# A change to a kernel

A Trainium2 kernel in raw Bass. Each change is traced through the code before it is run; then its result is given, and at the end why.

## The inputs

From the reference program:

~~~python
kernel_name = 'mk_decoder_preln_d2_seqx_r4_db0a2b'
~~~

The reference program's inputs, by name, type and shape:

~~~text
x: float32 [16, 112, 256]
ctx_1024: float32 [16, 375, 256]
mask_Bx1xSxS2_if1: int32 [16, 1, 112, 375]
mask_Bx1xSxS2_bk0: bool [16, 1, 112, 375]
L0_attn_qkv_w: float32 [3072, 256]
L0_attn_z_w: float32 [1024, 256]
L0_attn_b_w: float32 [8, 256]
L0_attn_a_w: float32 [8, 256]
L0_attn_conv_w: float32 [3072, 1, 4]
L0_attn_dt_bias: float32 [8]
L0_attn_A_log: float32 [8]
L0_attn_norm_w: float32 [128]
L0_attn_out_w: float32 [256, 1024]
L0_xattn_Wv: float32 [256, 256]
L0_xattn_Wk: float32 [256, 256]
L0_xattn_Wq: float32 [256, 256]
L0_xattn_Wo: float32 [256, 256]
L0_xattn_bo: float32 [256]
L0_ffn_gate_w: float32 [8, 256]
L0_ffn_gate_b: float32 [8]
L0_ffn_expert_w: float32 [8, 256, 256]
L0_ffn_expert_b: float32 [8, 256]
L1_attn_Wq: float32 [256, 256]
L1_attn_Wk: float32 [256, 256]
L1_attn_Wv: float32 [256, 256]
L1_xattn_Wq: float32 [256, 256]
L1_xattn_bq: float32 [256]
L1_xattn_Wk: float32 [256, 256]
L1_xattn_bk: float32 [256]
L1_xattn_Wv: float32 [256, 256]
L1_xattn_bv: float32 [256]
L1_xattn_Wo: float32 [256, 256]
L1_xattn_bo: float32 [256]
L1_ffn_w1_w: float32 [1024, 256]
L1_ffn_w1_s: float32 [1024]
L1_ffn_w2_w: float32 [1024, 256]
L1_ffn_w2_s: float32 [1024]
L1_ffn_h1_w: float32 [1024, 1024]
L1_ffn_h1_s: float32 [1024]
L1_ffn_h2_w: float32 [1024, 1024]
L1_ffn_h2_s: float32 [1024]
L1_ffn_w3_w: float32 [256, 1024]
L1_ffn_w3_s: float32 [256]
~~~

## The kernel

This version passes the check below. Parts that the changes do not touch are left out, as marked.

~~~python
from contextlib import ExitStack
import numpy as np
import concourse.bass as bass
from concourse import mybir
F32 = mybir.dt.float32
BF16 = mybir.dt.bfloat16
I32 = mybir.dt.int32
U8 = mybir.dt.uint8
ACT = mybir.ActivationFunctionType
ALU = mybir.AluOpType
AXX = mybir.AxisListType.X
B, T, D = 16, 112, 256
# ... lines 13 to 33 left out
NEAR, MID, FAR = PAIR, 2 * PAIR, 3 * PAIR
# ... lines 35 to 45 left out
nd_w0 nd_w1 ni_in c_in tri td_w pair_in pair off_w dn_in0 dn_in1 M_ps M R_ps R Y1 A Y2 less Y3 R_sum O squares o_var o_rstd On oT gated out gdn_x
# ... lines 47 to 65 left out
def memory(nc, ctx):
# ... lines 67 to 133 left out
    k.M = [four(w) for w in (k.big_a[0:T, 4, 0:G * FAR], spare[:, 2 * G * DK:2 * G * DK + G * FAR])]
    k.R = [p3(k.big_a[0:T, 6, :]), p3(k.big_b[0:T, 7, :])]
    at = 2 * G * DK + G * FAR
    k.A, k.A_less = four(spare[:, at:at + G * MID]), four(spare[:, at + G * MID:at + G * FAR])
# ... lines 138 to 198 left out
    first = (list(flat[0].values()) + [w for name, w in flat[1].items() if name != "o"]
# ... lines 200 to 367 left out
def is_unit(u):
    return 0 <= u < UNITS
def head_due(u, left):
    return (u + left) // NG if is_unit(u + left) and (u + left) % NG == 0 else None
# ... lines 372 to 447 left out
def gdn_pe(pe, k, s):
# ... lines 449 to 479 left out
    def values(f, slot):
        h, g = f // NG, f % NG
        if slot == 6:
            pe.wait_ge(s[f"vz_w{h % 2}"], 16 * (h // 2 + 1))
            if f:
                pe.wait_ge(s["W0"], f)
            else:
                pe.wait_ge(s["ba_in"], 1)
            project(k.vz_w[h % 2][:, V_], k.gdn_xT[:, g], 3, "proj_vz")
        elif slot == 8:
            if is_late(f - 1):
                pe.wait_ge(s["N0"], UNITS)
                pe.wait_ge(s["sz"], f)
            elif f >= 2:
                pe.wait_ge(s["gdn_x"], f - 1)
            project(k.vz_w[h % 2][:, Z_], k.gdn_xT[:, g], gate_z_bank(f), "proj_vz")
        elif slot == 13:
            pe.wait_ge(s["conv_v"], nth(f, 3, 2))
            for j, c in enumerate(PER_SEQ):
                ins = pe.transpose(ps[0:T, 3, j * DK:(j + 1) * DK], k.vT[:, c], k.ident[:, :])
            ins.then_inc(s["vtok"], 1)
    def solve(u, part):
        h, g = u // NG, u % NG
        M, R = k.M[u % 2], k.R[u % 2]
        if part == "M":
            pe.wait_ge(s["N0"], u + 1)
            pe.wait_ge(s[f"dn_in{h % 2}"], 192 * (h // 2 + 1))
            if is_late(u):
                pe.wait_ge(s["QG"], UNITS)
                pe.wait_ge(s["M"], u)
            elif u:
                pe.wait_ge(s["R_sum"], u)
            for j, c in enumerate(PER_SEQ):
                ins = pe.matmul(ps[0:T, matrix_bank(u), j * FAR:(j + 1) * FAR], k.N0[u % RINGS][:, c],
                                k.Dn[h % 2][:, g * G + j, 0:FAR], start=True, stop=True)
            ins.then_inc(s["M_ps"], 1)
        elif part == "R":
            pe.wait_ge(s["QG"], max(u + 1, AHEAD))
            if u:
                pe.wait_ge(s["R"], u)
            for j, c in enumerate(PER_SEQ):
                ins = pe.matmul(ps[0:T, 7, c], k.Dn[h % 2][:, g * G + j, :], k.QG[u % RINGS][:, c], start=True, stop=True)
            ins.then_inc(s["R_ps"], 1)
        elif part == "Y1":
            pe.wait_ge(s["M"], u + 1)
            pe.wait_ge(s["R"], u + 1)
            for j in range(G):
                ins = pe.matmul(ps[0:FAR, 5, j * FAR:(j + 1) * FAR], M[:, j, :], R[:, j, NEAR:], start=(j == 0), stop=True,
                                skip_group_check=True)
            ins.then_inc(s["Y1"], 1)
        elif part == "Y2":
            pe.wait_ge(s["A"], u + 1)
            for j in range(G):
                ins = pe.matmul(ps[0:MID, 5, j * FAR + NEAR:(j + 1) * FAR], M[0:FAR, j, 0:MID], k.A[0:FAR, j, :],
                                start=False, stop=True, skip_group_check=True)
            ins.then_inc(s["Y2"], 1)
        elif part == "Y3":
            pe.wait_ge(s["less"], u + 1)
            for j in range(G):
                ins = pe.matmul(ps[0:NEAR, 5, j * FAR + MID:(j + 1) * FAR], M[0:FAR, j, 0:NEAR], k.A_less[0:FAR, j, :],
                                start=False, stop=True, skip_group_check=True)
            ins.then_inc(s["Y3"], 1)
    def out_of(u):
# ... lines 543 to 546 left out
        for j in range(G):
            ins = pe.matmul(ps[0:T, 6, j * DK:(j + 1) * DK], k.R[u % 2][:, j, :], k.W0[u % 2][:, j * DK:(j + 1) * DK],
                            start=True, stop=True)
        ins.then_inc(s["O"], 1)
    def tail(u, slot):
        if slot == 2:
            pe.wait_ge(s["On"], u + 1)
            pe.wait_ge(s["sz"], min(u + 2, UNITS))
            if is_late(u):
                pe.wait_ge(s["gdn_x"], u)
            for j in range(G):
                ins = pe.transpose(ps[:, 4, j * T:(j + 1) * T], k.On[:, j * DK:(j + 1) * DK], k.ident[0:T, 0:T])
            ins.then_inc(s["oT"], 1)
        elif slot == 4:
            pe.wait_ge(s["gated"], u + 1)
            if u:
                pe.wait_ge(s["gdn_x"], u)
            else:
                pe.wait_ge(s["w_first"], W_FIRST)
            for j in range(G):
                ins = pe.matmul(ps[0:T, out_banks(u)[j // 2], (j % 2) * D:(j % 2 + 1) * D], k.oT[:, j * T:(j + 1) * T],
                                k.gdn_out_w[:, u // NG, :], start=True, stop=True)
                if u == UNITS - 1 and j == 1:
                    ins.then_inc(s["out"], 1)
            ins.then_inc(s["out"], 1)
    pe.wait_ge(s["c_ident"], 16)
    start_pe_turn(pe, k, s, 0)
    start_pe_gates(pe, k, s, 0)
    start_pe_turn(pe, k, s, 1)
    start_pe_tokens(pe, k, s, 0)
    start_pe_gates(pe, k, s, 1)
    start_pe_turn(pe, k, s, 2)
    start_pe_tokens(pe, k, s, 1)
    start_pe_gates(pe, k, s, 2)
    keys(0, 0)
    start_pe_turn(pe, k, s, 3)
    start_pe_tokens(pe, k, s, 2)
    start_pe_gates(pe, k, s, 3)
    keys(0, 2)
    start_pe_tokens(pe, k, s, 3)
    keys(1, 0)
    keys(0, 4)
    pe.wait_ge(s["c_gdn"], 96)
    start_pe_cum(pe, k, s)
    keys(1, 2)
    keys(0, 10)
    keys(1, 4)
    keys(2, 0)
    keys(1, 10)
    keys(2, 2)
    for a in range(3, AHEAD + 1):
        for slot in (4, 0, 10, 2):
            if slot in (4, 10):
                keys(a - 1, slot)
            elif a < AHEAD:
                keys(a, slot)
        if a == NG + 1:
            values(0, 6)
            values(0, 8)
    values(0, 13)
    solve(0, "M")
    solve(0, "R")
    for u in range(UNITS - AHEAD):
        a = u + AHEAD
        keys(a, 0)
        solve(u, "Y1")
        keys(a, 2)
        if u:
            tail(u - 1, 2)
        solve(u, "Y2")
        keys(a, 4)
        if u:
            tail(u - 1, 4)
        solve(u, "Y3")
        values(u + 1, 6)
        out_of(u)
        values(u + 1, 8)
        keys(a, 10)
        solve(u + 1, "M")
        solve(u + 1, "R")
        values(u + 1, 13)
    for u in range(UNITS - AHEAD, UNITS):
# ... lines 629 to 643 stand in the diff
            solve(u + 1, "R")
        out_of(u)
        if more:
            values(u + 1, 13)
    cross_head_pe(pe, k, s, 0, 1)
    cross_head_pe(pe, k, s, 0, 3)
    for slot in range(4):
        tail(UNITS - 1, slot)
    cross_head_pe(pe, k, s, 0, 2)
    for slot in (4, 5):
        tail(UNITS - 1, slot)
def gdn_act(act, k, s):
    ps = k.ps
    def keys(a, slot):
        h = a // NG
        k_bank, q_bank = key_banks(a)
        kT, qT = key_tiles(k, a)
        if slot == 0:
            act.wait_ge(s["proj_kq"], 2 * a + 1)
            act.activation(kT, ps[:, k_bank, 0:GT], ACT.Copy, scale=k.taps[:, h, 1, TAPS - 1:TAPS]).then_inc(s["tap_kq"], 1)
        elif slot == 2:
            act.wait_ge(s["proj_kq"], 2 * a + 2)
            act.activation(qT, ps[:, q_bank, 0:GT], ACT.Copy, scale=k.taps[:, h, 0, TAPS - 1:TAPS]).then_inc(s["tap_kq"], 1)
        elif slot == 3:
            act.wait_ge(s["logs"], 2 * a + 2)
            if a:
                act.wait_ge(s["gam"], a)
            act.activation(p3(k.gamma), k.cum[a % 2], ACT.Exp).then_inc(s["gamma"], 1)
    def values(f, slot):
        h = f // NG
        if slot == 6:
            act.wait_ge(s["proj_vz"], 2 * f + 1)
            act.activation(k.vT, ps[:, 3, 0:GT], ACT.Copy, scale=k.taps[:, h, 2, TAPS - 1:TAPS]).then_inc(s["tap_v"], 1)
        elif slot == 8:
            act.wait_ge(s["proj_vz"], 2 * f + 2)
            act.activation(k.zT, ps[:, gate_z_bank(f), 0:GT], ACT.Tanh, scale=0.5).then_inc(s["tanh"], 1)
        elif slot == 13:
            act.wait_ge(s["vtok"], f + 1)
            if f >= 2:
                act.wait_ge(s["O"], f - 1)
            act.activation(k.W0[f % 2], ps[0:T, 3, 0:G * DK], ACT.Copy).then_inc(s["W0"], 1)
    def solve(u, part):
        if part == "R":
            act.wait_ge(s["R_ps"], u + 1)
            if u >= 2:
                act.wait_ge(s["O"], u - 1)
            act.activation(k.R[u % 2], p3(ps[0:T, 7, 0:GT]), ACT.Copy).then_inc(s["R"], 1)
        elif part == "A":
            act.wait_ge(s["Y1"], u + 1)
            if u:
                act.wait_ge(s["less"], u)
            act.activation(k.A[0:FAR], four(ps[0:FAR, 5, 0:G * FAR])[:, :, NEAR:], ACT.Copy).then_inc(s["A"], 1)
    def squares(u):
        act.wait_ge(s["O"], u + 1)
        for j in range(G):
            ins = act.activation(k.On[:, j * DK:(j + 1) * DK], ps[0:T, 6, j * DK:(j + 1) * DK], ACT.Square, scale=DK ** -0.5,
                                 accum_out=k.var_eps[:, j:j + 1])
        ins.then_inc(s["squares"], 1)
    def scale_out(u):
        act.wait_ge(s["o_rstd"], u + 1)
        for j in range(G):
            ins = act.activation(k.On[:, j * DK:(j + 1) * DK], ps[0:T, 6, j * DK:(j + 1) * DK], ACT.Copy, scale=k.rstd[:, j:j + 1])
        ins.then_inc(s["On"], 1)
    def exp_table():
        act.activation(k.soft_max[:, 3, 0:1], k.minus_half[:, 0:1], ACT.Exp)
    act.wait_ge(s["c_ba"], 48)
    act.activation(k.decay[:, :], k.decay[:, :], ACT.Exp).then_inc(s["setup_act"], 1)
    start_act_copy(act, k, s, 0)
    start_act_gates(act, k, s, 0)
    start_act_copy(act, k, s, 1)
    start_act_gates(act, k, s, 1)
    start_act_copy(act, k, s, 2)
    start_act_gates(act, k, s, 2)
    start_act_copy(act, k, s, 3)
    start_act_gates(act, k, s, 3)
    act.wait_ge(s["c_gdn"], 96)
    keys(0, 0)
    start_act_soft_plus(act, k, s)
    keys(0, 2)
    start_act_cum(act, k, s)
    act.wait_ge(s["setup_pool"], 1)
    exp_table()
    keys(1, 0)
    keys(1, 2)
    keys(0, 3)
    keys(1, 3)
    keys(2, 0)
    keys(2, 2)
    keys(2, 3)
    for a in range(3, AHEAD):
        for slot in (0, 3, 2):
            keys(a, slot)
        if a == NG + 1:
            values(0, 6)
            values(0, 8)
    values(0, 13)
    solve(0, "R")
    for u in range(UNITS - AHEAD):
        a = u + AHEAD
        if u:
            scale_out(u - 1)
        keys(a, 0)
        solve(u, "A")
        keys(a, 2)
        keys(a, 3)
        values(u + 1, 6)
        squares(u)
        values(u + 1, 8)
# ... lines 752 to 763 stand in the diff
    squares(UNITS - 1)
    act.wait_ge(s["w_first"], W_FIRST)
    cross_head_act(act, k, s, 0, 1)
    scale_out(UNITS - 1)
    for part in (0, 2, 3, 4):
        cross_head_act(act, k, s, 0, part)
def gdn_dve(dve, k, s):
    ps = k.ps
    def other_taps(h, n, bank, dst, tapped, done, at):
        dve.wait_ge(s[tapped[0]], tapped[1])
        for i in range(1, TAPS):
            dve.scalar_tensor_tensor(p3(dst)[:, :, i:], p3(ps[:, bank, 0:GT])[:, :, 0:T - i],
                                     k.taps[:, h, n, TAPS - 1 - i:TAPS - i], p3(dst)[:, :, i:], ALU.mult, ALU.add).then_inc(s[done], 1)
            if i < TAPS - 1:
                dve.wait_ge(s[done], at + i)
    def keys(a, slot):
        h = a // NG
        k_bank, q_bank = key_banks(a)
        kT, qT = key_tiles(k, a)
        if slot == 2:
            other_taps(h, 1, k_bank, kT, ("tap_kq", 2 * a + 1), "conv_kq", 6 * a)
        elif slot == 3:
            other_taps(h, 0, q_bank, qT, ("tap_kq", 2 * a + 2), "conv_kq", 6 * a + 3)
        elif slot == 4:
            dve.wait_ge(s["kk"], a + 1)
            dve.wait_ge(s["gam"], a + 1)
            if a >= RINGS:
                dve.wait_ge(s["M_ps"], a - RINGS + 1)
                old = (a - RINGS) // NG
                dve.wait_ge(s[f"nd_w{old % 2}"], 256 * (old // 2 + 1))
            dve.tensor_tensor(p3(k.N0[a % RINGS]), p3(ps[0:T, k_bank, 0:GT]), k.gam[a % 2], ALU.mult).then_inc(s["N0"], 1)
        elif slot == 10:
            dve.wait_ge(s["kq"], a + 1)
            dve.wait_ge(s["gam"], a + 1)
            if a >= RINGS:
                dve.wait_ge(s["R_ps"], a - RINGS + 1)
            dve.tensor_tensor(p3(k.QG[a % RINGS]), p3(ps[0:T, q_bank, 0:GT]), k.gam[a % 2], ALU.mult).then_inc(s["QG"], 1)
    def values(f, slot):
        h = f // NG
        if slot == 7:
            other_taps(h, 2, 3, k.vT, ("tap_v", f + 1), "conv_v", 3 * f)
        elif slot == 9:
            dve.wait_ge(s["tanh"], f + 1)
            if is_late(f - 1):
                dve.wait_ge(s["gated"], f - 1)
            dve.scalar_tensor_tensor(k.sz[f % 2], k.zT, 1.0, ps[:, gate_z_bank(f), 0:GT], ALU.add, ALU.mult).then_inc(s["sz"], 1)
    def solve(u, part):
        y_ps = four(ps[0:FAR, 5, 0:G * FAR])
        if part == "M":
            dve.wait_ge(s["M_ps"], u + 1)
            if u >= 2:
                dve.wait_ge(s["Y3"], u - 1)
            dve.tensor_tensor(k.M[u % 2], four(ps[0:T, matrix_bank(u), 0:G * FAR]),
                              k.off_blocks[:, 0:FAR].unsqueeze(1).to_broadcast([T, G, FAR]), ALU.mult).then_inc(s["M"], 1)
        elif part == "less":
            dve.wait_ge(s["Y2"], u + 1)
            if u:
                dve.wait_ge(s["Y3"], u)
            dve.tensor_tensor(k.A_less[0:FAR], y_ps[:, :, MID:], k.A[0:FAR, :, NEAR:], ALU.subtract).then_inc(s["less"], 1)
        elif part == "R":
            dve.wait_ge(s["Y3"], u + 1)
            R = k.R[u % 2][0:FAR, :, NEAR:]
            dve.tensor_tensor(R, R, y_ps, ALU.add).then_inc(s["R_sum"], 1)
    def tail(u, slot):
        g = u % NG
        if slot == 3:
            dve.wait_ge(s["oT"], u + 1)
            if u == 0:
                dve.wait_ge(s["setup_dve"], 1)
            dve.scalar_tensor_tensor(k.oT, ps[:, 4, 0:GT], k.norm_w[:, 0:1], k.sz[u % 2], ALU.mult, ALU.mult).then_inc(s["gated"], 1)
        elif slot == 5:
            dve.wait_ge(s["out"], u + 1)
            for n in range(G // 2):
                xs = k.x[:, g * G + 2 * n:g * G + 2 * n + 2, :]
                if u == UNITS - 1 and n == 1:
                    dve.wait_ge(s["out"], u + 2)
                ins = dve.tensor_tensor(xs, xs, two(ps[0:T, out_banks(u)[n], :]), ALU.add)
            ins.then_inc(s["gdn_x"], 1)
    def rows(h, ts):
        for t in ts:
            if t < HALF:
                invert_half_row(dve, k, s, h, t)
            else:
                join_halves(dve, k, s, h, t - HALF)
    start_dve_stats(dve, k, s, 0)
    for g in range(1, NG):
        start_dve_stats(dve, k, s, g)
        start_dve_scale(dve, k, s, g - 1)
    start_dve_scale(dve, k, s, NG - 1)
    dve.wait_ge(s["c_gdn"], 96)
    keys(0, 2)
    start_dve_gate_in(dve, k, s)
    keys(0, 3)
    start_dve_gate_out(dve, k, s)
    for a in range(1, AHEAD + 1):
        for slot in (2, 4, 3, 10):
            if a == 1 and slot == 2:
                start_dve_bias(dve, k, s)
            elif a == 1 and slot == 4:
                keys(1, 3)
            elif a == NG + 1 and slot == 3:
                rows(0, range(1, HALF + 2))
                rows_first(dve, k, s, 0)
            elif a == NG + 3 and slot == 4:
                for part in (1, 2, 3):
                    join(dve, k, s, 0, part)
            elif a == NG + 4 and slot == 4:
                values(0, 7)
            if slot in (4, 10):
                keys(a - 1, slot)
            elif a < AHEAD and (a, slot) != (1, 3):
                keys(a, slot)
        if a == 2:
            dve.tensor_scalar(k.norm_w[:, :], k.norm_w[:, :], -0.5, None, ALU.mult).then_inc(s["setup_dve"], 1)
    values(0, 9)
    solve(0, "M")
    for u in range(UNITS - AHEAD):
        a = u + AHEAD
        h4, h3, h2, h1 = head_due(u, 4), head_due(u, 3), head_due(u, 2), head_due(u, 1)
        if h1:
            join(dve, k, s, h1, 3)
        if h3 is not None:
            rows(h3, (7,))
        keys(a, 2)
        if u:
            tail(u - 1, 3)
        solve(u, "less")
        keys(a, 3)
        if u:
            tail(u - 1, 5)
        solve(u, "R")
        if h4 is not None:
            rows(h4, (1, 2, 3))
        if h3 is not None:
            rows(h3, (8,))
            rows_first(dve, k, s, h3)
        if h2 is not None:
            join(dve, k, s, h2, 1)
        keys(a, 4)
        values(u + 1, 7)
        if h4 is not None:
            rows(h4, (4,))
        values(u + 1, 9)
        keys(a, 10)
        solve(u + 1, "M")
        if h4 is not None:
            rows(h4, (5, 6))
    for u in range(UNITS - AHEAD, UNITS):
        more = is_unit(u + 1)
        h4, h3, h2 = head_due(u, 4), head_due(u, 3), head_due(u, 2)
        if h4 is not None:
            rows(h4, range(1, 4))
        if h3 is not None:
            rows(h3, range(7, HALF + 2))
# ... lines 918 to 932 stand in the diff
            join(dve, k, s, h2, 3)
        tail(u - 1, 5)
    cross_head_dve(dve, k, s, 0, 1)
    for slot in (3, 5):
        if slot == 5:
            mask_rows(dve, k, s, 0)
        tail(UNITS - 1, slot)
def gdn_pool(pool, k, s):
    def logs(a):
        h, g = a // NG, a % NG
        if a == 0:
            pool.wait_ge(s["gates"], 3)
        pool.wait_ge(s[f"cum_in{a % 2}"], 16 * (a // 2 + 1))
        cum = k.cum[a % 2]
        pool.tensor_tensor(cum, cum, k.gate_rows[:, 0, h, G * g:G * g + G].unsqueeze(2).to_broadcast([T, G, T]), ALU.add).then_inc(s["logs"], 1)
        pool.wait_ge(s["logs"], 2 * a + 1)
        pool.tensor_scalar(cum, cum, 0.0, None, ALU.min).then_inc(s["logs"], 1)
    def gammas(a):
        pool.wait_ge(s["gamma"], a + 1)
        if a >= 2:
            pool.wait_ge(s["QG"], a - 1)
        pool.tensor_tensor(k.gam[a % 2], p3(k.gamma), k.minus_upto[:, :].unsqueeze(1).to_broadcast([T, G, T]), ALU.mult).then_inc(s["gam"], 1)
    def root(u):
        pool.wait_ge(s["squares"], u + 1)
        pool.tensor_scalar(k.var_eps[:, :], k.var_eps[:, :], 1e-6, None, ALU.add).then_inc(s["o_var"], 1)
        pool.wait_ge(s["o_var"], u + 1)
        pool.tensor_tensor(k.rstd[:, :], k.var_eps[:, :], k.minus_half[:, :], ALU.pow).then_inc(s["o_rstd"], 1)
    for g in range(NG):
        start_pool_root(pool, k, s, g)
    pool.wait_ge(s["xn"], NG)
    for tile in k.Dn:
        pool.memset(tile, 0.0).then_inc(s["zeros"], 1)
    pool.wait_ge(s["c_gdn"], 96)
    logs(0)
    for a in range(AHEAD):
        logs(a + 1)
        gammas(a)
        if a == NG + 1:
            join(pool, k, s, 0, 0)
    for u in range(UNITS - AHEAD):
        h2 = head_due(u, 2)
        gammas(u + AHEAD)
        if h2 is not None:
            join(pool, k, s, h2, 0)
        if is_unit(u + AHEAD + 1):
            logs(u + AHEAD + 1)
        if h2 is not None:
            join(pool, k, s, h2, 2)
        root(u)
    for u in range(UNITS - AHEAD, UNITS):
        h3, h2 = head_due(u, 3), head_due(u, 2)
        if u > UNITS - AHEAD:
            root(u - 1)
        if h2 is not None:
            join(pool, k, s, h2, 2)
        if h3 is not None:
            join(pool, k, s, h3, 0)
    cross_norm_pool(pool, k, s, 0, 0)
    root(UNITS - 1)
def gdn_sp(sp, k, s, a):
    def cumulative(unit):
        h, g = unit // NG, unit % NG
        if unit == 0:
            sp.wait_ge(s["cum_w"], 16)
        if unit >= 2:
            sp.wait_ge(s["gamma"], unit - 1)
        sp.dma_start(k.cum[unit % 2], k.cum_d[h, G * g:G * g + G].unsqueeze(0).to_broadcast([T, G, T])).then_inc(s[f"cum_in{unit % 2}"], 16)
    def diagonal(unit):
        h, g = unit // NG, unit % NG
        if unit % NG == 0 and h >= 2:
            sp.wait_ge(s["ni_in"], 32 * (h - 1))
            sp.wait_ge(s["c_in"], 32 * (h - 1))
        sp.wait_ge(s["N0"], unit + 1)
        for p in range(PAIRS):
            at = slice(p * PAIR, (p + 1) * PAIR)
            sp.dma_start(k.nd[h % 2, g * G:(g + 1) * G, p].rearrange("s j t -> j s t"),
                         p3(k.N0[unit % RINGS])[at, :, at]).then_inc(s[f"nd_w{h % 2}"], 16)
    def half(tile, e):
        return tile[e * B * PAIRS:(e + 1) * B * PAIRS, :]
    def square(tile):
# ... lines 1013 to 1058 left out
    for u in range(-AHEAD, UNITS):
# ... lines 1060 to 1067 left out
        if is_unit(unit):
# ... lines 1069 to 1071 left out
            if is_unit(unit + 2):
# ... lines 1073 to 1077 left out
        if is_unit(f) and f % NG == 0 and 1 <= f // NG < HEADS - 1:
# ... lines 1079 to 1192 left out
def cross_head_dve(dve, k, s, l, part):
    if part == 0 and l == 0:
        dve.wait_ge(s["w_first"], W_FIRST)
        dve.wait_ge(s["gdn_x"], UNITS - NG + 1)
        cross_norm_dve(dve, k, s, 0, 0, 0)
        dve.wait_ge(s["R_ps"], UNITS)
        dve.wait_ge(s["proj_vz"], 2 * UNITS)
        dve.memset(k.neg_max, 0.0)
        for p in range(2):
            ins = dve.memset(k.Vx[p][:, :, :, XD:], 1.0)
        ins.then_inc(s["setup_dve"], 1)
        dve.wait_ge(s["setup_dve"], 2)
    elif part == 0:
        dve.wait_ge(s["w_x1"], 96)
        dve.wait_ge(s["attn_x"], 2)
        cross_norm_dve(dve, k, s, 1, 0, 0)
        for m in range(KD):
            for z in range(2):
                at = slice(2 * m + z, 2 * m + z + 1)
                dve.tensor_scalar(k.k_bias[:, at], k.xb_col[:, 1, m:m + 1], k.k_keep[:, z:z + 1], k.k_keep[:, 2 + z:3 + z],
                                  ALU.mult, ALU.add)
                ins = dve.tensor_scalar(k.q_bias[:, at], k.xb_col[:, 0, m:m + 1], k.q_keep[:, 2 + z:3 + z], None, ALU.mult)
        ins.then_inc(s["k_bias"], 1)
    else:
        if l:
            dve.wait_ge(s["lnT"], nth(LN_ATTN + NG - 1, KD, KD - 1))
        cross_norm_dve(dve, k, s, l, 0, 1)
# ... lines 1220 to 1249 left out
def cross_pe(pe, k, s, l):
# ... lines 1251 to 1343 left out
    def values(n, c, at):
        for i in range(KD):
            ins = pe.matmul(ps[0:CK, 7, at:at + D], k.ctx[n % 2][:, i, c * CK:(c + 1) * CK],
                            w["v"][:, i, :], start=(i == 0), stop=(i == KD - 1))
        return ins
    def queries(seq):
# ... lines 1350 to 1356 left out
        values(n, 2, KD * T).then_inc(s["q_proj"], 1)
    def values_01(seq):
        n = base + seq
        if seq:
# ... lines 1361 to 1363 left out
            values(n, 0, 0)
        values(n, 1, D).then_inc(s["v_proj"], 1)
    def values_first():
# ... lines 1367 to 1370 left out
        values(base, 0, 0)
# ... lines 1372 to 1446 left out
        before, b_q = quad_at(step - 1)
# ... lines 1448 to 1537 left out
        before, b_q = quad_at(step - 1)
# ... lines 1539 to 1619 left out
        before, b_q = quad_at(step - 1)
# ... lines 1621 to 1705 left out
        before, b_q = quad_at(step - 1)
# ... lines 1707 to 1885 left out
def attention_pe(pe, k, s):
# ... lines 1887 to 1905 left out
    for g in range(NG):
        more = g < NG - 1
        if more:
# ... lines 1909 to 1919 left out
        if more:
# ... lines 1921 to 1931 left out
        if more:
# ... lines 1933 to 1943 left out
def attention_act(act, k, s):
# ... lines 1945 to 1949 left out
    def values(g):
        act.wait_ge(s["v_ps"], g + 1)
        if g:
            act.wait_ge(s["A_PV"], 2 * g)
        for n in range(G // 2):
            ins = act.activation(k.v_attn[:, 2 * n:2 * n + 2, :], two(ps[0:T, 6 + n, :]), ACT.Copy)
        ins.then_inc(s["v_sb"], 1)
    queries(0)
    values(0)
    for g in range(NG):
        more = g < NG - 1
        if more:
# ... lines 1962 to 1966 left out
        if more:
# ... lines 1968 to 1972 left out
        if more:
            values(g + 1)
    for part in (2, 4, 3):
        cross_head_act(act, k, s, 1, part)
def attention_dve(dve, k, s):
# ... lines 1978 to 1981 left out
    for g in range(NG):
# ... lines 1983 to 2001 left out
        if g == NG - 2:
            cross_head_dve(dve, k, s, 1, 0)
            cross_head_dve(dve, k, s, 1, 1)
# ... lines 2005 to 2052 left out
COMBINED = (("C11", 0), ("C11", 1), ("U", 0), ("R", 0), ("C22", 0), ("W", 0), ("C12", 0), ("C21", 0),
            ("U", 1), ("R", 1), ("C22", 1), ("W", 1), ("C12", 1), ("C21", 1),
            ("U", 2), ("R", 2), ("C22", 2), ("W", 2), ("C11", 2), ("C12", 2), ("C21", 2),
            ("U", 3), ("R", 3), ("C22", 3), ("W", 3), ("C11", 3), ("C12", 3), ("C21", 3))
# ... lines 2057 to 2107 left out
def ffn_pe(pe, k, s):
# ... lines 2109 to 2125 left out
    def tile_after_first(q, m):
# ... lines 2127 to 2131 left out
        if m:
            summed(q, "R", m - 1)
# ... lines 2134 to 2244 left out
def ffn_dve(dve, k, s):
# ... lines 2246 to 2259 left out
    def combine(q, m):
# ... lines 2261 to 2269 left out
        dve.wait_ge(s["combined"], combined_done(q, "R", m))
# ... lines 2271 to 2281 left out
    for g in range(NG):
        q, more = 2 * g + 1, g < NG - 1
# ... lines 2284 to 2299 left out
        if more:
# ... lines 2301 to 2304 left out
        if more:
# ... lines 2306 to 2467 left out
~~~

## The check

Each version is built for the chip and then run in the instruction-level simulator with its race detector on. The run must end, and the outputs must be finite and agree with the reference within bounds. A version can fail by a data race, a semaphore race, a deadlock, NaN or inf, wrong values, a read of memory that it has not written, or a refusal by the build. The simulator fills memory that was never written with NaN and refuses most reads of bytes that still belong to an earlier tile. The race detector takes semaphore waits and drains, with what follows from them, as order. Queue order serves between TensorE's matmuls and transposes, except in the row-tile case below; on another engine it does not order a compute instruction's write after an earlier compute instruction's read, whatever the distance. It also counts as data races, when nothing orders them, two engines on one PSUM bank and 32-partition quadrant, reads included; two matmuls from different row tiles of one tiling mode into one bank and quadrant; and two Pool instructions in which different Q7 cores both read or both write the same 16 partitions, the cores being counted from each operand's start partition. A wait on an engine's compute instruction covers its earlier compute instructions. Most reads of SBUF or PSUM bytes last written under another tensor's name are refused, padding included.

## Change 1, to the kernel above

~~~diff
--- before.py
+++ after.py
@@ -629,15 +629,16 @@
         more = is_unit(u + 1)
         solve(u, "Y1")
         if more:
+            values(u + 1, 8)
+            solve(u, "Y2")
             values(u + 1, 6)
+            tail(u - 1, 2)
+            solve(u + 1, "M")
         else:
             pe.wait_ge(s["sz"], UNITS)
             cross_head_pe(pe, k, s, 0, 0)
-        tail(u - 1, 2)
-        solve(u, "Y2")
-        if more:
-            values(u + 1, 8)
-            solve(u + 1, "M")
+            solve(u, "Y2")
+            tail(u - 1, 2)
         solve(u, "Y3")
         tail(u - 1, 4)
         if more:
@@ -752,12 +753,11 @@
         solve(u + 1, "R")
         values(u + 1, 13)
     for u in range(UNITS - AHEAD, UNITS):
-        more = is_unit(u + 1)
+        solve(u, "A")
         scale_out(u - 1)
-        solve(u, "A")
-        if more:
+        if is_unit(u + 1):
+            values(u + 1, 8)
             values(u + 1, 6)
-            values(u + 1, 8)
             solve(u + 1, "R")
             squares(u)
             values(u + 1, 13)
@@ -918,15 +918,17 @@
             rows_first(dve, k, s, h3)
         if h2 is not None:
             join(dve, k, s, h2, 1)
-        tail(u - 1, 3)
         solve(u, "less")
         if more:
+            values(u + 1, 9)
+        tail(u - 1, 3)
+        if more:
             values(u + 1, 7)
-            values(u + 1, 9)
-            solve(u + 1, "M")
         else:
             cross_head_dve(dve, k, s, 0, 0)
         solve(u, "R")
+        if more:
+            solve(u + 1, "M")
         if h4 is not None:
             rows(h4, range(4, 7))
         if h2 is not None:
~~~

### Trace

1. The hunks, with L = UNITS - AHEAD (first late u).
- PE late loop: values(u+1,8), the z projection, moves ahead of Y2; values(u+1,6) goes after Y2; tail(u-1,2) goes after both; solve(u+1,"M") stays before Y3. It touches bank 3, gate_z_bank, bank 4, bank 5, matrix_bank, and proj_vz, oT, Y2 and M_ps.
- PE last trip: Y2 goes before tail(u-1,2).
- ACT late loop: solve(u,"A") goes before scale_out(u-1), and values 8 before values 6. It touches A, On, zT, vT, tanh and tap_v.
- DVE late loop: tail(u-1,3) goes after "less" and after values(u+1,9); values 9 goes before values 7; solve(u+1,"M") goes after solve(u,"R"). It touches sz[f%2], oT, vT, M, and gated and sz.

2. proj_vz. Does the swapped PE order break the counts 2f+1 and 2f+2? The body of `project` is left out, but ACT's two waits imply one increment per projection. ACT now waits first in slot 8 for `2 * f + 2`, which covers both projections. Slot 6's `2 * f + 1` then holds as well. Both increments come from PE, so the exact count 2f+1 no longer names vz's v part, but ACT never acts on it alone. No premature read follows.

3. Can ACT hang on 2f+2? At u=L, f=L+1. PE issues Y1(L), then slot 8, which waits `s["N0"], UNITS` and `s["sz"], f` = L+1. DVE's values(L,9) in the last steady trip gives L+1. Y2 waits A ≥ L+1, and ACT now issues solve(L,"A") first in the trip. Slot 6 waits W0 ≥ L+1, which comes from ACT's values(L,13) of the last steady trip. ACT's scale_out(L-1) waits o_rstd ≥ L; Pool's root(L-1) waits squares ≥ L, issued by ACT in its last steady trip. So proj_vz reaches 2f+2 and ACT's tanh reaches f+1 = L+2. This closes.

4. zT and ACT. Might tanh overwrite zT while DVE still reads it for f-1? The slot 8 projection follows PE's wait `s["sz"], f`, and ACT waits on that projection, so values(f-1,9) is complete. Closed.

5. DVE order. For `tail(u-1,3)` the read is `k.sz[u % 2]` with its own u equal to u-1. values(u+1,9) writes `k.sz[f % 2]` with f=u+1. Both are the same slot: (u+1)%2 = (u-1)%2. Does anything guard the moved write? Yes: `if is_late(f - 1): dve.wait_ge(s["gated"], f - 1)`, which is gated ≥ u. Who raises gated to u? Only `tail(u-1,3)`, by its `.then_inc(s["gated"], 1)`, making the count (u-1)+1 = u.

6. The gated count by hand. Steady DVE trips run `if u: tail(u - 1, 3)` for u=1..L-1, so tails 0..L-2 leave gated at L-1. Late trip u=L: "less" waits Y2 ≥ L+1, which PE delivers as in step 3. Next comes values(L+1,9): tanh ≥ L+2 is met, then gated ≥ L. The count is L-1. The increment to L belongs to tail(L-1,3), which now stands after this wait on the same DVE stream. DVE cannot reach it, and no other printed line increments gated. In the old order tail(u-1,3) came first and the wait was met.

7. Is the guard active at u=L? The definition of is_late is left out. Its uses pair it with conditions true only once all keys are issued: `s["N0"], UNITS` and `s["QG"], UNITS`. The late loop begins exactly there, so f-1=L is taken as late. Were it to begin later, any late trip with is_late true would still hang. PE relies on is_late to use a freed bank for z, which fits the late loop from its start.

8. Consequences of the block. PE continues to tail(L-1,2), which waits On ≥ L and sz ≥ L+1, both met, then solve(L+1,"M"). Y3(L) waits less ≥ L+1, which DVE did issue. tail(L-1,4) then waits gated ≥ L and stops. DVE values(u+1,7) and later solves never run, so ACT stops in turn at values(L+1,13), which needs vtok, or earlier.

9. Remaining places. DVE's M after R: R(u) waits Y3 ≥ u+1 and PE's M_ps(u+1) precedes Y3, so this adds no cycle. PE solve(u+1,"M") waits M ≥ u+1, given by M(u) one trip earlier. ACT's A before scale_out: A needs Y1 and the previous less, both earlier. Whether gate_z_bank of the moved projection clashes with bank 5, bank 4 or matrix_bank depends on omitted lines; not judged.

10. Weighing. The self-wait of DVE on gated in the first late trip is certain on every schedule where is_late(L) holds. The moved bank accesses show no printed race before it. The forecast is that the run stops with DVE waiting for gated ≥ L, an increment standing behind it in its own queue.

Verdict before the run: it deadlocks (chance of passing: 3 in 100).

### Result

The version deadlocked.

~~~text
DeadlockException: Deadlock detected!
simulate(): machine quiescent with 13 timeline(s) still parked — deadlock:
  Core 0: DVE waits for an instruction of its own.
  Core 0: DVE is stuck at I-17818 (TensorScalarPtr, kernel.py:809): s_gated (Sem182) is 23 and must be >= 24. DVE I-17820 (TensorScalarPtr, kernel.py:833) would add 1, but comes 1 instruction after this wait, on the same engine; 8 more instructions would add to it.
  Core 0: SP is stuck at I-595 (EventSemaphore, just before kernel.py:1033): s_tri (Sem159) is 117 and must be >= 128. DVE I-17833 (TensorTensor, kernel.py:399) would add 1, but comes 8 instructions after I-17818, where DVE is stuck; 10 more instructions would add to it.
  Core 0: ACT is stuck at I-
~~~

## Trying a fix

Steps 5 and 6 found it: s_gated 23 against 24 is DVE's own late guard, L = 24. tail(u-1,3) must precede values(u+1,9). Hidden beside it: at f = 28, slot 8 now reads vz_w[1] before slot 6's weight wait, so slot 8 needs that wait.

~~~diff
--- before.py
+++ after.py
@@ -488,4 +488,5 @@
             project(k.vz_w[h % 2][:, V_], k.gdn_xT[:, g], 3, "proj_vz")
         elif slot == 8:
+            pe.wait_ge(s[f"vz_w{h % 2}"], 16 * (h // 2 + 1))
             if is_late(f - 1):
                 pe.wait_ge(s["N0"], UNITS)
@@ -920,8 +921,7 @@
             join(dve, k, s, h2, 1)
         solve(u, "less")
+        tail(u - 1, 3)
         if more:
             values(u + 1, 9)
-        tail(u - 1, 3)
-        if more:
             values(u + 1, 7)
         else:
~~~

DVE raises gated to u before its guard asks for u. oT needs only Y2, the v projection and On, none of which waits on the moved DVE work. The weight wait stands where slot 6's stood before the change, so it should add no cycle. The remaining risk is the left-out gate_z_bank, out_banks and out_of waits, since z now precedes oT and the W0 wait. Chance of passing: 82 in 100.

The patched version passed the check.

The run confirms that `gated` now rises before its guard; the patched version was not run on a chip. The DVE hunk cures the deadlock and gives up only the place of `values(u + 1, 9)` ahead of `tail(u - 1, 3)`. The try's list of what oT needs is too short: PE's `tail(u - 1, 2)` also waits for `sz` to reach `min(u + 1, UNITS)` and, where `is_late(u - 1)` holds, for `gdn_x` to reach u - 1. DVE raises both in earlier trips, so they close no cycle. The weight wait was never tested alone. That slot 8 "needs" it is a guess: the slot does come first, but left-out SP and PE lines may already order the load. It repeats slot 6's wait in the steady loop.

## Why change 1 failed

The rule is that a wait whose missing increment stands behind it in its own in-order queue can never be met. The wait here is `dve.wait_ge(s["gated"], f - 1)` in slot 9. Before the change `tail(u - 1, 3)` stood first and raised the count to the u that this wait asks for. Dropping the wait instead would let the new value replace `k.sz[(u - 1) % 2]` before its read. The Trainium skill's PSUM page gives VectorE a strict FIFO queue, so a chip would hang too (not run).

The trace in hindsight. The forecast of the trace was right, and by the true cause; step 6 decided it. Step 7 took `is_late(L)` as true from its uses, since the definition is left out; the stop at 24 settles that the guard is active at u = 24. Step 2 inferred one `proj_vz` increment per projection from a left-out body. Step 1's list of what the swap moves leaves out the `vz_w` wait, which stands in slot 6 only, and no later step asks about it. DVE stopped at f = 25, before the new head's weights at f = 28, so the run does not settle whether that mattered. The clash of `gate_z_bank` that step 9 left open is not reported. The patched version keeps the PE and ACT reorder and passes, which settles it for the check there, with the added weight wait in place, not for a chip.

To carry over. When calls are reordered on one engine, list each moved call's waits and find who increments each count. If a wait cannot be met without an increment from the same in-order queue, that increment must stay ahead of the wait. Where the wait is conditional in a loop, count at the first trip in which it is active.
